# Attention pass: new placement of the front-end units within each TensorE slot, with the ScalarE read order adapted

A Trainium2 kernel in raw Bass, reviewed for correctness before it was run.

## The reference

~~~python
import numpy as np
import jax
import jax.numpy as jnp
def _softmax(x, axis=-1):
    return jax.nn.softmax(x, axis=axis)
def _gelu(x):
    return jax.nn.gelu(x, approximate=True)
def _silu(x):
    return jax.nn.silu(x)
def _sigmoid(x):
    return jax.nn.sigmoid(x)
def _layernorm(x, axis=-1, eps=1e-05):
    m = jnp.mean(x, axis=axis, keepdims=True)
    v = jnp.var(x, axis=axis, keepdims=True)
    return (x - m) / jnp.sqrt(v + eps)
def _scatter_add(tgt, idx, src, axis=0):
    return tgt.at[idx].add(src)
def _segment_sum(src, seg, n):
    return jax.ops.segment_sum(src, seg, n)
kernel_name = 'mk_lm_tower_d1_tok_ids1024_r4_81d992'
def setup_inputs(seed: int=0):
    np.random.seed(seed)
    _w = jnp.asarray
    def _rec_inputs():
        import jax
        import jax.numpy as jnp
        _rk = jax.random.key(seed)
        x = jax.random.randint(jax.random.fold_in(_rk, 1), (64, 128), 0, 12564, jnp.int32)
        return x
    x = _rec_inputs()
    def _L0_tok_setup():
        import jax, jax.numpy as jnp
        import numpy as np
        BVS = 262144
        BD = 64
        MD = 256
        B, T = (4, 2048)
        SRC_VOCAB = 50257
        key = jax.random.key(seed)
        k_ids, k_emb, k_proj = jax.random.split(key, 3)
        ids = jax.random.randint(k_ids, (B, T), 0, SRC_VOCAB, dtype=jnp.int64 if jax.config.jax_enable_x64 else jnp.int32).astype(jnp.int32)
        emb_weight = jax.random.normal(k_emb, (BVS, BD), dtype=jnp.float32) * 0.02
        proj_weight = jax.random.normal(k_proj, (MD, BD), dtype=jnp.float32) * 0.02
        scale = jnp.float32(0.05)
        return {'ids': ids, 'emb_weight': emb_weight, 'proj_weight': proj_weight, 'scale': scale}
    _L0_tok_all = _L0_tok_setup()
    _L0_tok_in = {k: v for k, v in _L0_tok_all.items() if k in ('emb_weight', 'proj_weight', 'scale')}
    del _L0_tok_all
    def _L0_attn_setup():
        import jax, jax.numpy as jnp
        import numpy as np
        DIM = 256
        HEADS = 8
        DIM_QK = 64
        MAX_POS = 10
        SCALE = DIM_QK ** (-0.5)
        key = jax.random.key(seed)
        ks = jax.random.split(key, 6)
        b, n = (4, 512)
        x = jax.random.normal(ks[0], (b, n, DIM), dtype=jnp.float32)
        mask = jnp.ones((b, n), dtype=bool)
        s = DIM ** (-0.5)
        W_qk = jax.random.normal(ks[1], (DIM, DIM_QK * HEADS * 2), dtype=jnp.float32) * s
        W_v = jax.random.normal(ks[2], (DIM, DIM), dtype=jnp.float32) * s
        W_out = jax.random.normal(ks[3], (DIM, DIM), dtype=jnp.float32) * s
        b_out = jnp.zeros((DIM,), dtype=jnp.float32)
        conv = jax.random.normal(ks[4], (HEADS, 2 * MAX_POS + 1), dtype=jnp.float32) * 0.02
        return {'x': x, 'mask': mask, 'W_qk': W_qk, 'W_v': W_v, 'W_out': W_out, 'b_out': b_out, 'conv': conv}
    _L0_attn_all = _L0_attn_setup()
    _L0_attn_in = {k: v for k, v in _L0_attn_all.items() if k in ('mask', 'W_qk', 'W_v', 'W_out', 'b_out', 'conv')}
    del _L0_attn_all
    def _L0_ffn_setup():
        import jax, jax.numpy as jnp
        import numpy as np
        BLOCK = 32
        W_BITS = 4
        ACT_BITS = 16
        def act_qdq(x):
            qmax = 2.0 ** (ACT_BITS - 1) - 1.0
            scale = jnp.maximum(jnp.max(jnp.abs(x)) / qmax, 1e-12)
            return jnp.clip(jnp.round(x / scale), -qmax - 1.0, qmax) * scale
        def fixed_qdq_u16(x):
            scale = 1.0 / 65536.0
            return jnp.clip(jnp.round(x / scale), 0.0, 65535.0) * scale
        def lpbq_dequant(w):
            O, I = w.shape
            qmax = 2.0 ** (W_BITS - 1) - 1.0
            wb = w.reshape(O, I // BLOCK, BLOCK)
            s = jnp.maximum(jnp.max(jnp.abs(wb), axis=-1, keepdims=True) / qmax, 1e-12)
            wq = jnp.clip(jnp.round(wb / s), -qmax - 1.0, qmax) * s
            return wq.reshape(O, I)
        key = jax.random.key(seed)
        k1, k2, k3, k4 = jax.random.split(key, 4)
        B, S, H, I = (2, 1024, 256, 768)
        x = jax.random.normal(k1, (B, S, H), jnp.float32)
        w_gate = jax.random.normal(k2, (I, H), jnp.float32) * 0.02
        w_up = jax.random.normal(k3, (I, H), jnp.float32) * 0.02
        w_down = jax.random.normal(k4, (H, I), jnp.float32) * 0.02
        return {'x': x, 'w_gate': w_gate, 'w_up': w_up, 'w_down': w_down}
    _L0_ffn_all = _L0_ffn_setup()
    _L0_ffn_in = {k: v for k, v in _L0_ffn_all.items() if k in ('w_gate', 'w_up', 'w_down')}
    del _L0_ffn_all
    return {'x': x, 'L0_tok_emb_weight': _L0_tok_in['emb_weight'], 'L0_tok_proj_weight': _L0_tok_in['proj_weight'], 'L0_tok_scale': _L0_tok_in['scale'], 'L0_attn_mask': _L0_attn_in['mask'], 'L0_attn_W_qk': _L0_attn_in['W_qk'], 'L0_attn_W_v': _L0_attn_in['W_v'], 'L0_attn_W_out': _L0_attn_in['W_out'], 'L0_attn_b_out': _L0_attn_in['b_out'], 'L0_attn_conv': _L0_attn_in['conv'], 'L0_ffn_w_gate': _L0_ffn_in['w_gate'], 'L0_ffn_w_up': _L0_ffn_in['w_up'], 'L0_ffn_w_down': _L0_ffn_in['w_down']}
def reference(x, L0_tok_emb_weight, L0_tok_proj_weight, L0_tok_scale, L0_attn_mask, L0_attn_W_qk, L0_attn_W_v, L0_attn_W_out, L0_attn_b_out, L0_attn_conv, L0_ffn_w_gate, L0_ffn_w_up, L0_ffn_w_down):
    import jax
    import jax.numpy as jnp
    def _L0_tok_ref(ids, emb_weight, proj_weight, scale):
        import jax, jax.numpy as jnp
        import numpy as np
        BVS = 262144
        BD = 64
        MD = 256
        B, T = (4, 2048)
        SRC_VOCAB = 50257
        bvs = emb_weight.shape[0]
        t = ids.astype(jnp.int32)
        mod = jnp.int32(bvs - 1)
        mixed = jnp.int32(36313) * t[..., 1:] ^ jnp.int32(27191) * t[..., :-1]
        o_rest = jnp.mod(mixed, mod)
        o_first = jnp.full(t.shape[:-1] + (1,), mod, dtype=jnp.int32)
        o = jnp.concatenate([o_first, o_rest], axis=-1)
        h = emb_weight[o]
        h = jnp.einsum('btd,md->btm', h, proj_weight)
        return h * scale.astype(h.dtype)
    def _L0_attn_ref(x, mask, W_qk, W_v, W_out, b_out, conv):
        import jax, jax.numpy as jnp
        import numpy as np
        DIM = 256
        HEADS = 8
        DIM_QK = 64
        MAX_POS = 10
        SCALE = DIM_QK ** (-0.5)
        b, n, _ = x.shape
        h, dqk = (HEADS, DIM_QK)
        dv = DIM // h
        qk = x @ W_qk
        q, k = jnp.split(qk, 2, axis=-1)
        v = x @ W_v
        q = q.reshape(b, n, h, dqk).transpose(0, 2, 1, 3)
        k = k.reshape(b, n, h, dqk).transpose(0, 2, 1, 3)
        v = v.reshape(b, n, h, dv).transpose(0, 2, 1, 3)
        dots = jnp.einsum('bhid,bhjd->bhij', q, k) * SCALE
        seq = jnp.arange(n)
        dist = jnp.clip(seq[None, :] - seq[:, None], -MAX_POS, MAX_POS) + MAX_POS
        bias = conv[:, dist]
        attn = jax.nn.softmax(dots + bias[None], axis=-1)
        out = jnp.einsum('bhij,bhjd->bhid', attn, v)
        out = out.transpose(0, 2, 1, 3).reshape(b, n, h * dv)
        return out @ W_out + b_out
    def _L0_ffn_ref(x, w_gate, w_up, w_down):
        import jax, jax.numpy as jnp
        import numpy as np
        BLOCK = 32
        W_BITS = 4
        ACT_BITS = 16
        def act_qdq(x):
            qmax = 2.0 ** (ACT_BITS - 1) - 1.0
            scale = jnp.maximum(jnp.max(jnp.abs(x)) / qmax, 1e-12)
            return jnp.clip(jnp.round(x / scale), -qmax - 1.0, qmax) * scale
        def fixed_qdq_u16(x):
            scale = 1.0 / 65536.0
            return jnp.clip(jnp.round(x / scale), 0.0, 65535.0) * scale
        def lpbq_dequant(w):
            O, I = w.shape
            qmax = 2.0 ** (W_BITS - 1) - 1.0
            wb = w.reshape(O, I // BLOCK, BLOCK)
            s = jnp.maximum(jnp.max(jnp.abs(wb), axis=-1, keepdims=True) / qmax, 1e-12)
            wq = jnp.clip(jnp.round(wb / s), -qmax - 1.0, qmax) * s
            return wq.reshape(O, I)
        x = act_qdq(x)
        up = act_qdq(x @ lpbq_dequant(w_up).T)
        gate = act_qdq(x @ lpbq_dequant(w_gate).T)
        sig = fixed_qdq_u16(jax.nn.sigmoid(gate))
        gate = act_qdq(gate * sig)
        o = act_qdq(gate * up)
        return o @ lpbq_dequant(w_down).T
    h = _L0_tok_ref(x, L0_tok_emb_weight, L0_tok_proj_weight, L0_tok_scale)
    h = h + _L0_attn_ref(_layernorm(h, axis=-1), L0_attn_mask, L0_attn_W_qk, L0_attn_W_v, L0_attn_W_out, L0_attn_b_out, L0_attn_conv)
    h = h + _L0_ffn_ref(_layernorm(h, axis=-1), L0_ffn_w_gate, L0_ffn_w_up, L0_ffn_w_down)
    return h
_drawn_inputs = setup_inputs
def setup_inputs(seed=0):
    import zlib
    import numpy as np
    out = dict(_drawn_inputs(seed))
    spreads = {'L0_attn_b_out': (0.0, 0.1)}
    factors = {'L0_attn_W_qk': 30.26, 'L0_attn_conv': 64.0}
    for name, (base, spread) in spreads.items():
        noise = np.random.default_rng([zlib.crc32(name.encode()), seed]).standard_normal(out[name].shape)
        drawn = base * np.exp(spread * noise) if base else spread * noise
        out[name] = jnp.asarray(drawn.astype(out[name].dtype))
    for name, factor in factors.items():
        out[name] = (out[name] * factor).astype(out[name].dtype)
    return out
~~~

## The kernel before

This version passed the check below.

Parts that the change does not touch are left out, as marked.

~~~python
from contextlib import ExitStack
import concourse.bass as bass
from concourse import mybir
ALU = mybir.AluOpType
ACT = mybir.ActivationFunctionType
F32 = mybir.dt.float32
F16 = mybir.dt.float16
I32 = mybir.dt.int32
U32 = mybir.dt.uint32
I16 = mybir.dt.int16
U16 = mybir.dt.uint16
AX_X = mybir.AxisListType.X
RMAX = bass.bass_isa.ReduceOp.max
P = 128
NSEQ = 64
GS = 4
NG = NSEQ // GS
GT = GS * P
VOC = 262144
ED = 64
DM = 256
DT = DM // P
H = 8
HP = H // 2
DV = DM // H
MAXPOS = 10
FF = 768
FT = FF // P
CT = 3
NCH = FT // CT
NB = 4
CW = CT * GT
WBLK = 32
EPS = 1e-5
QMAX = 32767.0
TINY = 1e-12
HASH_A, HASH_B = 36313, 27191
HASH_BITS = 18
SC_E = 2.0 ** 10
SC_P = 2.0 ** 10
SC_X = 2.0 ** 6
SC_G = 2.0 ** 6
SC_V = 2.0 ** 10
SC_O = 2.0 ** 8
SC_WO = 2.0 ** 8
SC_W = 2.0 ** 10
QK_SCALE = 64.0 ** -0.5
def build(nc, x, emb, proj, scale, w_qk, w_v, w_out, b_out, conv, w_gate, w_up, w_down, out):
    with ExitStack() as keep:
        def sb(name, shape, dt):
            return keep.enter_context(nc.sbuf_tensor(name, shape, dt))
# ... lines 52 to 61 left out
        with ExitStack() as attn:
            def sba(name, shape, dt):
                return attn.enter_context(nc.sbuf_tensor(name, shape, dt))
# ... lines 65 to 78 left out
            W = FF * DM // P
            free = t["big"][:, NSEQ * DM * 2:]
            a["raw"] = [free[:, 2 * i * W:2 * (i + 1) * W].bitcast(F32) for i in range(3)]
            a["levels"] = free[:, 6 * W:7 * W]
            a["steps"] = sba("steps", [P, 3, FF * DM // P // WBLK], F32)
            a["inv_steps"] = sba("inv_steps", [P, 3, FF * DM // P // WBLK], F32)
            a["quant"] = attn.enter_context(nc.semaphore("quant"))
# ... lines 86 to 88 left out
def prepare(nc, t, a, x, emb, proj, scale, w_qk, w_v, w_out, b_out, conv, w_gate, w_up, w_down):
    with ExitStack() as ctx:
        def sb(name, shape, dt):
            return ctx.enter_context(nc.sbuf_tensor(name, shape, dt))
        def sem(name):
            return ctx.enter_context(nc.semaphore(name))
# ... lines 95 to 116 left out
        scale_s = sb("scale_s", [P, 1], F32)
        raw = a["raw"]
        window_d = nc.dram_tensor("window_scratch", [P, 2 * P * H], F32, kind="Internal").ap()
        ps_a = ctx.enter_context(nc.psum_tensor("ps_a", [P, 512], F32))
        ps_b = ctx.enter_context(nc.psum_tensor("ps_b", [P, 512], F32))
        ps_m = ctx.enter_context(nc.psum_tensor("ps_m", [P, ED], F32))
        ps_ge = ctx.enter_context(nc.psum_tensor("ps_ge", [P, 512], F32))
        ps_go = ctx.enter_context(nc.psum_tensor("ps_go", [P, 512], F32))
        ps_w = ctx.enter_context(nc.psum_tensor("ps_w", [P, 2, 512], F32))
# ... lines 126 to 144 left out
        def _(sp):
# ... lines 146 to 150 left out
            for i, (w, tiles) in enumerate(((w_up, FT), (w_gate, FT), (w_down, DT))):
                sp.dma_start(raw[i][:, :].rearrange("p (t n) -> p t n", t=tiles),
                             w.rearrange("(t p) n -> p t n", p=P)).then_inc(ffw_in[i], 16)
            sp.wait_ge(windowed, 3)
# ... lines 155 to 167 left out
        def _(pool):
# ... lines 169 to 183 left out
            for n in range(2 * GS):
                pool.indirect_dma_start(a["emb_rows"][:, n // GS, n % GS, :], None, emb,
                                        bass.IndirectOffsetOnAxis(ap=rows[:, n:n + 1], axis=0)).then_inc(gathered, 16)
            pool.wait_ge(gathered, 16 * 2 * GS)
# ... lines 188 to 207 left out
        def _(dve):
# ... lines 209 to 211 left out
            dve.wait_ge(hashing, 2)
            dve.tensor_scalar(low_bits[:, :], mixed[:, :], VOC - 1, None, ALU.bitwise_and).then_inc(hashing, 1)
            dve.tensor_scalar(high_bits[:, :], mixed[:, :], HASH_BITS, None, ALU.arith_shift_right).then_inc(hashing, 1)
            dve.wait_ge(hashing, 4)
            dve.tensor_tensor(bucket[:, :], low_bits[:, :], high_bits[:, :], ALU.add).then_inc(hashing, 1)
# ... lines 217 to 234 left out
            dve.wait_ge(attn_in, 48)
            dve.tensor_scalar(a["wo"][:, 0, :, :], wo_s[:, :, :], SC_WO, None, ALU.mult).then_inc(fold, 1)
            dve.wait_ge(fold, 3)
            dve.scalar_tensor_tensor(a["wo"][:, 1, :, :], wo_s[:, :, :], SC_WO, a["wo"][:, 0, :, :],
# ... lines 239 to 243 left out
            for hl, parity in ((0, 0), (0, 1)):
                ps = (ps_ge, ps_go)[parity][:, 0:HP * ED].rearrange("p (c d) -> p c d", d=ED)
                dve.tensor_scalar(a["g"][:, 0, :, parity * ED:(parity + 1) * ED], ps,
                                  SC_G * QK_SCALE, None, ALU.mult).then_inc(fold, 1)
            dve.wait_ge(fold, 6)
            for parity in range(2):
# ... lines 250 to 254 left out
            for k, (w, ps, sc) in enumerate(((a["mv"], ps_w[:, 0, 0:DM], SC_V), (a["pt"], ps_w[:, 1, 0:DM], SC_P))):
                dve.tensor_scalar(w[:, 0, :], ps, sc, None, ALU.mult).then_inc(fold, 1)
                dve.wait_ge(fold, 9 + 2 * k)
                dve.scalar_tensor_tensor(w[:, 1, :], ps, sc, w[:, 0, :], ALU.mult, ALU.subtract).then_inc(fold, 1)
# ... lines 259 to 289 left out
def quantise(dve, a, i):
    NB = FF * DM // P // WBLK
    quant, steps, inv_steps = a["quant"], a["steps"], a["inv_steps"]
    blocks = a["raw"][i][:, :].rearrange("p (b k) -> p b k", k=WBLK)
    lv = a["levels"][:, :].rearrange("p (b k) -> p b k", k=WBLK)
    def block_steps():
# ... lines 296 to 317 left out
def attention(nc, t, a, emb, h2):
    with ExitStack() as ctx:
        def sb(name, shape, dt):
            return ctx.enter_context(nc.sbuf_tensor(name, shape, dt))
        def sem(name):
            return ctx.enter_context(nc.semaphore(name))
# ... lines 324 to 349 left out
        ps_f = ctx.enter_context(nc.psum_tensor("ps_front", [P, 2, 512], F32))
        ps_s = ctx.enter_context(nc.psum_tensor("ps_scores", [P, 2, 512], F32))
        ps_p = ctx.enter_context(nc.psum_tensor("ps_probs", [P, 2, 512], F32))
        ps_o = ctx.enter_context(nc.psum_tensor("ps_o", [P, 512], F32))
        ps_y = ctx.enter_context(nc.psum_tensor("ps_y", [P, 512], F32))
# ... lines 355 to 392 left out
        block = ctx.enter_context(nc.Block())
        V0, V1, NORMAL_SPLIT, NORMAL_WHOLE, RAW, H0, H1, Q0, Q1, Q2, Q3 = units = list(range(11))
        UNITS = len(units)
        def units_of(g):
            if g == -2:
                return [RAW, H0, H1]
            if g == -1:
                return [NORMAL_SPLIT, NORMAL_WHOLE, Q0, Q1, Q2, Q3, RAW, H0, H1]
            if g == NG - 2:
                return [k for k in units if k not in (RAW, H0, H1)]
            return [V0, V1] if g == NG - 1 else units
        def before(g, k):
            if not isinstance(g, int):
                return g * UNITS + (len(units_of(-2)) + len(units_of(-1)) + k)
            return sum(len(units_of(e)) for e in range(-2, g)) + units_of(g).index(k)
        def grouped(eng, front0, slot):
            front0()
# ... lines 410 to 420 left out
        def _(pe):
            def unit_ready(g, k):
                mine = units_of(g) if isinstance(g, int) else units
                other_bank = k != mine[0] and (mine[mine.index(k) - 1] - k) % 2
                wait(pe, front_read, before(g, k) - (1 if other_bank else 0))
            def turn_raw(G):
                pe.wait_ge(e_split, G * 2 + 2)
                unit_ready(G - 2, RAW)
                for s in range(GS):
                    last = pe.transpose(ps_f[:, RAW % 2, 0:GT // 2].bitcast(F16)[:, s * P:(s + 1) * P], e_hl[:, s, :],
                                        a["ident16"][:, :])
                last.then_inc(front_done, 1)
            def project_raw(G, k):
                if k == H0:
                    pe.wait_ge(front_read, before(G - 2, RAW) + 1)
                unit_ready(G - 2, k)
                for s in (2 * (k - H0), 2 * (k - H0) + 1):
                    for hl in range(2):
                        last = pe.matmul(ps_f[:, k % 2, s % 2 * DM:(s % 2 + 1) * DM], eT_hl[:, s * P:(s + 1) * P],
                                         a["pt"][:, hl, :], start=hl == 0, stop=hl == 1)
                last.then_inc(front_done, 1)
            def turn_normal_split(G):
                pe.wait_ge(x_split, G * 3 + 3)
                unit_ready(G - 1, NORMAL_SPLIT)
                for s in range(GS):
                    last = pe.transpose(ps_f[:, NORMAL_SPLIT % 2, 0:GT // 2].bitcast(F16)[:, s * P:(s + 1) * P],
                                        x_hl[:, s, :], a["ident16"][:, :])
                last.then_inc(front_done, 1)
            def turn_normal_whole(G):
                unit_ready(G - 1, NORMAL_WHOLE)
                for s in range(GS):
                    last = pe.transpose(ps_f[:, NORMAL_WHOLE % 2, s * P:(s + 1) * P],
                                        x_dup[:, s, :, :].rearrange("p u d -> p (u d)"), t["ident32"][:, :])
                last.then_inc(front_done, 1)
            def queries(G, pair):
                k = Q0 + pair
                unit_ready(G - 1, k)
                if pair == 0:
                    pe.wait_ge(front_read, before(G - 1, NORMAL_SPLIT) + 1)
                for hl in range(2):
                    last = pe.matmul(ps_f[:, k % 2, :], a["g"][:, hl, pair, :], xT_hl[:, :], start=hl == 0, stop=hl == 1)
                last.then_inc(front_done, 1)
            def values(G, k):
                unit_ready(G, k)
                for s in (2 * k, 2 * k + 1):
                    for hl in range(2):
                        last = pe.matmul(ps_f[:, k % 2, s % 2 * DM:(s % 2 + 1) * DM], xT_hl[:, s * P:(s + 1) * P],
                                         a["mv"][:, hl, :], start=hl == 0, stop=hl == 1)
                last.then_inc(front_done, 1)
            def front_units(g, s):
                nxt, raw = is_seq((g + 1) * GS), is_seq((g + 2) * GS)
                if s == 0 and is_seq(g * GS):
                    return [lambda: values(g, V0), lambda: values(g, V1)]
                if s == 1 and nxt:
                    return [lambda: turn_normal_split(g + 1), lambda: turn_normal_whole(g + 1)] + (
                        [lambda: turn_raw(g + 2)] if raw else [])
                if s == 2 and nxt:
                    return ([lambda: project_raw(g + 2, H0), lambda: project_raw(g + 2, H1)] if raw else []) + [
                        lambda: queries(g + 1, 0)]
                if s == 3 and nxt:
                    return [lambda: queries(g + 1, 1), lambda: queries(g + 1, 2), lambda: queries(g + 1, 3)]
                return []
            def slot(g, s, par):
                n = g * GS + s
                front = front_units(g, s)
                if is_seq(n):
                    if s == 0:
                        pe.wait_ge(front_read, before(g - 1, Q3) + 1)
                    wait(pe, biased, n)
                    for pair in range(HP):
                        for parity in range(2):
                            r = slice(parity * ED, (parity + 1) * ED)
                            last = pe.matmul(ps_s[:, parity, pair * P:(pair + 1) * P], qT[r, par, pair, s * P:(s + 1) * P],
                                             xT[r, par, s * P:(s + 1) * P], start=True, stop=True)
                    last.then_inc(scores, 1)
                if is_seq(n - 2):
                    pe.wait_ge(o_normed, n - 1)
                    wait(pe, h2_done, n - 2)
                    for k in range(DT):
                        last = pe.transpose(ps_y[:, k * P:(k + 1) * P],
                                            o_s[:, s % 2, :, :].rearrange("p h d -> p (h d)")[:, k * P:(k + 1) * P],
                                            t["ident32"][:, :])
                    last.then_inc(o_turned, 1)
                if front:
                    front[0]()
                if is_seq(n - 1):
                    b = (s + 1) % 2
                    pe.wait_ge(exped, n)
                    wait(pe, p_copied, n - 1)
                    for q in range(H):
                        last = pe.transpose(ps_p[:, q // HP, q % HP * P:(q % HP + 1) * P], lg[:, b, q, :], t["ident32"][:, :])
                    last.then_inc(p_turned, 1)
                if len(front) > 1:
                    front[1]()
                if is_seq(n - 2):
                    pe.wait_ge(o_high, n - 1)
                    pe.wait_ge(o_low, n - 1)
                    terms = [(k, xh, wh) for k in range(DT) for xh, wh in ((0, 0), (1, 0), (0, 1))]
                    for i, (k, xh, wh) in enumerate(terms):
                        last = pe.matmul(ps_y[:, DM:2 * DM], oT_hl[:, s % 2, xh, k * P:(k + 1) * P], a["wo"][:, wh, k, :],
                                         start=i == 0, stop=i == len(terms) - 1)
                    last.then_inc(projected, 1)
                if len(front) > 2:
                    front[2]()
                if is_seq(n - 1):
                    if s == 1:
                        pe.wait_ge(front_read, before(g, V1) + 1)
                    pe.wait_ge(p_copied, n)
                    wait(pe, o_normed, n - 1)
                    for q in range(H):
                        h = 2 * (q % HP) + q // HP
                        last = pe.matmul(ps_o[:, h * (DV + 1):(h + 1) * (DV + 1)], pT[:, b, q, :],
                                         v_aug[:, par if s else 1 - par, (s - 1) % GS, h, :], start=True, stop=True)
                    last.then_inc(mixed, 1)
            pe.wait_ge(ones_set, 1)
            def turn_weights(n):
                i, j = n // 3, n % 3
                pe.wait_ge(a["quant"], 5 * i + 5)
                wait(pe, ffw_low, n - 1)
                for q in range(4):
                    if i < 2:
                        kt, ot = (4 * j + q) // FT, (4 * j + q) % FT
                        src = a["raw"][i][:, ot * DM + kt * P:ot * DM + (kt + 1) * P]
                    else:
                        kt, ot = (4 * j + q) // DT, (4 * j + q) % DT
                        src = a["raw"][i][:, ot * FF + kt * P:ot * FF + (kt + 1) * P]
                    last = pe.transpose(ps_p[:, n % 2, q * P:(q + 1) * P], src, t["ident32"][:, :])
                last.then_inc(ffw_turned, 1)
            def front0():
                turn_raw(0)
                turn_weights(0)
                turn_weights(1)
                project_raw(0, H0)
                project_raw(0, H1)
                turn_weights(2)
                turn_normal_split(0)
                turn_normal_whole(0)
                for pair in range(HP):
                    queries(0, pair)
                turn_raw(1)
                for n in range(3, 6):
                    turn_weights(n)
                project_raw(1, H0)
                project_raw(1, H1)
                for n in range(6, 9):
                    turn_weights(n)
                pe.wait_ge(ffw_low, 9)
            grouped(pe, front0, slot)
        @block.scalar
        def _(act):
            def unit(g, k):
                act.wait_ge(front_done, before(g, k) + 1)
            def copy_raw(G):
                unit(G - 2, RAW)
                act.copy(eT_hl[:, :], ps_f[:, RAW % 2, 0:GT // 2].bitcast(F16)).then_inc(front_read, 1)
            def copy_h(G, k):
                if k == H0:
                    wait(act, residual, G)
                    wait(act, stats1, G * 2)
                unit(G - 2, k)
                act.mul(h_res[:, 2 * (k - H0):2 * (k - H0) + 2, :], ps_f[:, k % 2, :].rearrange("p (s f) -> p s f", f=DM),
                        a["h_scale"][:, 0:1]).then_inc(front_read, 1)
            def copy_normal_split(G):
                unit(G - 1, NORMAL_SPLIT)
                act.copy(xT_hl[:, :], ps_f[:, NORMAL_SPLIT % 2, 0:GT // 2].bitcast(F16)).then_inc(front_read, 1)
            def copy_normal_whole(G, par):
                unit(G - 1, NORMAL_WHOLE)
                wait(act, scores, (G - 1) * GS)
                act.mul(xT[:, par, :], ps_f[:, NORMAL_WHOLE % 2, :], 1.0 / SC_X).then_inc(front_read, 1)
            def copy_queries(G, par, pair):
                k = Q0 + pair
                unit(G - 1, k)
                act.mul(qT[:, par, pair, :], ps_f[:, k % 2, :], 1.0 / (SC_X * SC_G)).then_inc(front_read, 1)
            def copy_values(G, par, k):
                if k == V0:
                    wait(act, mixed, (G - 1) * GS)
                unit(G, k)
                act.mul(v_aug[:, par, 2 * k:2 * k + 2, :, 0:DV].rearrange("p s h d -> p (s h) d"),
                        ps_f[:, k % 2, :].rearrange("p (h d) -> p h d", d=DV),
                        1.0 / (SC_X * SC_V)).then_inc(front_read, 1)
            def front_units(g, s, par):
                nxt, raw = is_seq((g + 1) * GS), is_seq((g + 2) * GS)
                if s == 0 and is_seq(g * GS):
                    return [lambda: copy_values(g, par, V0), lambda: copy_values(g, par, V1)]
                if s == 1 and nxt:
                    return [lambda: copy_normal_split(g + 1), lambda: copy_normal_whole(g + 1, 1 - par)] + (
                        [lambda: copy_raw(g + 2)] if raw else [])
                if s == 2 and nxt:
                    return ([lambda: copy_h(g + 2, H0), lambda: copy_h(g + 2, H1)] if raw else []) + [
                        lambda: copy_queries(g + 1, 1 - par, 0)]
                if s == 3 and nxt:
                    return [lambda: copy_queries(g + 1, 1 - par, 1), lambda: copy_queries(g + 1, 1 - par, 2),
                            lambda: copy_queries(g + 1, 1 - par, 3)]
                return []
            def slot(g, s, par):
                n = g * GS + s
                front = front_units(g, s, par)
                if is_seq(n - 1):
                    b = (s + 1) % 2
                    act.wait_ge(shifted, n)
                    act.activation(lg[:, b, :, :], lg[:, b, :, :], ACT.Exp).then_inc(exped, 1)
                if is_seq(n - 2):
                    act.wait_ge(o_turned, n - 1)
                    wait(act, projected, n - 3)
                    act.mul(oT_hl[:, s % 2, 0, :], ps_y[:, 0:DM], SC_O).then_inc(o_high, 1)
                if front:
                    front[0]()
                if is_seq(n - 1):
                    act.wait_ge(p_turned, n)
                    wait(act, mixed, n - 2)
                    act.copy(pT[:, b, :, :].rearrange("p (u q) j -> p u (q j)", u=2), ps_p[:, :, :]).then_inc(p_copied, 1)
                for unit_read in front[1:]:
                    unit_read()
                if is_seq(n - 4):
                    act.wait_ge(aggr2, n - 3)
                    wait(act, dev_maxed, n - 5)
                    act.activation(dev[:, s % 2, :], h2[:, n - 4, :], ACT.Identity, bias=mv2[:, s % GS, 0:1],
                                   scale=-1.0).then_inc(dev_done, 1)
            def front0():
                copy_raw(0)
                high_weights(0)
                high_weights(1)
                copy_h(0, H0)
                copy_h(0, H1)
                high_weights(2)
                copy_normal_split(0)
                copy_normal_whole(0, 0)
                for pair in range(HP):
                    copy_queries(0, 0, pair)
                copy_raw(1)
                for n in range(3, 6):
                    high_weights(n)
                copy_h(1, H0)
                copy_h(1, H1)
                for n in range(6, 9):
                    high_weights(n)
            def high_weights(n):
                act.wait_ge(ffw_turned, n + 1)
                act.activation(transposed(t, n // 3, n % 3, 0), ps_p[:, n % 2, :], ACT.Copy, scale=SC_W).then_inc(ffw_high, 1)
            grouped(act, front0, slot)
        @block.gpsimd
        def _(pool):
            pool.memset(v_aug[:, :, :, :, DV:DV + 1].rearrange("p b s h u -> p (b s h u)"), 1.0).then_inc(ones_set, 1)
            def rstd_of_h(G):
                pool.wait_ge(stats1, G * 2 + 2)
                pool.tensor_tensor(var1[:, :], mv1[:, :, 1], a["eps"][:, :], ALU.add).then_inc(rstd_step, 1)
                pool.wait_ge(rstd_step, G * 3 + 1)
                pool.tensor_tensor(rstd1[:, :], var1[:, :], a["minus_half"][:, :], ALU.pow).then_inc(rstd_step, 1)
                pool.wait_ge(rstd_step, G * 3 + 2)
                wait(pool, x_split, G * 3)
                pool.tensor_tensor(rs1[:, :], rstd1[:, :], a["x_scale"][:, 0:1].to_broadcast([P, GS]), ALU.mult).then_inc(rstd_step, 1)
            def copy_row_numbers(G, par):
                wait(pool, gathered[par], gathered_count(G - 2, par))
                pool.wait_ge(x_split, (G - 2) * 3 + 3)
                pool.sem_inc(carried, 1)
# ... lines 676 to 678 left out
            def gather(par, s):
                pool.indirect_dma_start(a["emb_rows"][:, par, s, :], None, emb,
                                        bass.IndirectOffsetOnAxis(ap=row_numbers[:, par, s:s + 1], axis=0)).then_inc(gathered[par], 16)
            def add_bias(G):
                pool.wait_ge(front_read, before(G - 2, H1) + 1)
                pool.tensor_tensor(h2[:, bass.ts(G, GS), :], h_res[:, :, :],
                                   a["bout"][:, :].unsqueeze(1).to_broadcast([P, GS, DM]), ALU.add).then_inc(residual, 1)
# ... lines 686 to 719 left out
        def _(dve):
            def split_raw(G, par):
                wait(dve, gathered[par], gathered_count(G, par))
                rows = a["emb_rows"][:, par, :, :]
                if not (isinstance(G, int) and G == 0):
                    dve.wait_ge(front_done, before(G - 3, RAW) + 1)
                dve.tensor_scalar(e_hl[:, :, 0:ED], rows, SC_E, None, ALU.mult).then_inc(e_split, 1)
                dve.wait_ge(e_split, G * 2 + 1)
                dve.scalar_tensor_tensor(e_hl[:, :, ED:2 * ED], rows, SC_E, e_hl[:, :, 0:ED],
                                         ALU.mult, ALU.subtract).then_inc(e_split, 1)
            def stats_h(G):
                dve.wait_ge(front_read, before(G - 2, H1) + 1)
                for s in range(GS):
                    last = dve.bn_stats(bn6[:, s, :], h_res[:, s, :])
# ... lines 734 to 843 left out
def feed_forward(nc, t, h2, out):
    with ExitStack() as ctx:
        c = {}
        for name in ("s_x", "k_x", "s_gate", "s_up", "k_gate", "k_up", "s_p", "k_p", "k_o", "s_y"):
            c[name] = ctx.enter_context(nc.sbuf_tensor(name, [P, 1], F32))[:, :]
        h2_d = nc.dram_tensor("h2_scratch", [P, NSEQ * DM], F32, kind="Internal").ap()
        qu_d = nc.dram_tensor("qu_scratch", [P, NG * NCH * CW], I16, kind="Internal").ap()
        amax = ctx.enter_context(nc.sbuf_tensor("amax", [P, 4], F32))
        acc = ctx.enter_context(nc.sbuf_tensor("acc", [P, 2], F32))
        acc2 = ctx.enter_context(nc.sbuf_tensor("acc2", [P, 2], F32))
        a_tok = ctx.enter_context(nc.sbuf_tensor("a_tok", [P, NSEQ], F32))
        xq = ctx.enter_context(nc.sbuf_tensor("xq_hl", [P, 2, DT, NSEQ * P], F16))
# ... lines 856 to 860 left out
        down = {"qu": parts[0].bitcast(I16).rearrange("p (b n) -> p b n", b=NB),
# ... lines 862 to 864 left out
                "loaded": [ctx.enter_context(nc.semaphore(f"d_loaded{i}")) for i in range(NB)]}
# ... lines 866 to 872 left out
def input_scale(nc, ctx, t, c, a_tok):
    tok = ctx.enter_context(nc.sbuf_tensor("x_tok", [P, NSEQ], F32))
    mx = ctx.enter_context(nc.sbuf_tensor("x_mx", [P, 1], F32))
    gx = ctx.enter_context(nc.sbuf_tensor("x_gx", [P, 1], F32))
    step = ctx.enter_context(nc.semaphore("x_step"))
    reduced = ctx.enter_context(nc.semaphore("x_reduced"))
# ... lines 879 to 882 left out
    def dve_part(dve):
# ... lines 884 to 890 left out
        dve.wait_ge(step, 4)
        dve.tensor_scalar(a_tok[:, :], rstd[:, :], c["k_x"], None, ALU.mult).then_inc(step, 1)
        dve.wait_ge(step, 5)
    return pool_part, dve_part
def gate_up_scales(nc, ctx, c, amax):
    mx = ctx.enter_context(nc.sbuf_tensor("ug_mx", [P, 2], F32))
    gx = ctx.enter_context(nc.sbuf_tensor("ug_gx", [P, 2], F32))
    sx = ctx.enter_context(nc.sbuf_tensor("ug_sx", [P, 1], F32))
    inv = ctx.enter_context(nc.sbuf_tensor("ug_inv", [P, 2], F32))
    step = ctx.enter_context(nc.semaphore("ug_step"))
    reduced = ctx.enter_context(nc.semaphore("ug_reduced"))
# ... lines 902 to 904 left out
    def dve_part(dve):
        dve.tensor_scalar(sx[:, :], c["s_x"], 1.0 / SC_W, None, ALU.mult).then_inc(step, 1)
        dve.tensor_reduce(mx[:, :], amax[:, :].rearrange("p (w c) -> p w c", w=2), AX_X, ALU.max).then_inc(step, 1)
        dve.wait_ge(reduced, 1)
# ... lines 909 to 912 left out
        for i, s in enumerate(("s_up", "s_gate")):
            dve.tensor_scalar(c[s], c[s], TINY, None, ALU.max).then_inc(step, 1)
        dve.wait_ge(step, 6)
        for i, s in enumerate(("s_up", "s_gate")):
            dve.reciprocal(inv[:, i:i + 1], c[s]).then_inc(step, 1)
        dve.wait_ge(step, 8)
        for i, k in enumerate(("k_up", "k_gate")):
            dve.tensor_scalar(c[k], inv[:, i:i + 1], sx[:, :], None, ALU.mult).then_inc(step, 1)
    return pool_part, dve_part, (step, 10)
def product_scale(nc, ctx, c, acc, sa, sb_, factor, s_out, k_out, divide=1.0):
    names = ("gx", "unit", "sc", "inv")
    gx, unit, sc, inv = (ctx.enter_context(nc.sbuf_tensor(f"{s_out}_{n}", [P, 1], F32))[:, :] for n in names)
    step = ctx.enter_context(nc.semaphore(f"{s_out}_step"))
    reduced = ctx.enter_context(nc.semaphore(f"{s_out}_reduced"))
    def pool_part(pool):
        pool.partition_all_reduce(gx, acc[:, 1:2], P, RMAX).then_inc(reduced, 1)
    def dve_part(dve):
        if sb_ is None:
            dve.tensor_scalar(unit, c[sa], factor, None, ALU.mult).then_inc(step, 1)
        else:
            dve.tensor_scalar(unit, c[sa], c[sb_], None, ALU.mult).then_inc(step, 1)
        dve.wait_ge(step, 1)
        dve.wait_ge(reduced, 1)
        dve.tensor_scalar(sc, gx, unit, 1.0 / QMAX, ALU.mult, ALU.mult).then_inc(step, 1)
        dve.wait_ge(step, 2)
        dve.tensor_scalar(sc, sc, TINY, None, ALU.max).then_inc(step, 1)
        dve.wait_ge(step, 3)
        dve.reciprocal(inv, sc).then_inc(step, 1)
        dve.tensor_scalar(c[s_out], sc, 1.0 / divide, None, ALU.mult).then_inc(step, 1)
        dve.wait_ge(step, 5)
        dve.tensor_scalar(c[k_out], inv, unit, None, ALU.mult).then_inc(step, 1)
        dve.wait_ge(step, 6)
    return pool_part, dve_part
def chunk_products(pe, ps, w, ch, xq, tok):
    for f in range(CT):
        cols = slice((ch * CT + f) * P, (ch * CT + f + 1) * P)
        terms = [(k, wh, xh) for k in range(DT) for wh, xh in ((0, 0), (0, 1), (1, 0))]
        for i, (k, wh, xh) in enumerate(terms):
            last = pe.matmul(ps[:, f, :], w[:, wh, k, cols], xq[:, xh, k, tok], start=i == 0, stop=i == len(terms) - 1)
    return last
def pass_max(nc, t, c, h2, a_tok, xq, amax, h2_d):
    with ExitStack() as ctx:
        def sb(name, shape, dt):
            return ctx.enter_context(nc.sbuf_tensor(name, shape, dt))
        def sem(name):
            return ctx.enter_context(nc.semaphore(name))
# ... lines 959 to 961 left out
        ps_x = ctx.enter_context(nc.psum_tensor("ps_x", [P, DT, 512], F32))
        ps_c = [ctx.enter_context(nc.psum_tensor(f"ps_c{i}", [P, CT, 512], F32)) for i in range(2)]
# ... lines 964 to 1008 left out
        def _(act):
# ... lines 1010 to 1013 left out
            round_(0)
            groups(act, lambda g, more: more and round_(g + 1))
        @block.vector
        def _(dve):
# ... lines 1018 to 1049 left out
def pass_gate(nc, t, c, xq, amax, acc):
    with ExitStack() as ctx:
        def sb(name, shape, dt):
            return ctx.enter_context(nc.sbuf_tensor(name, shape, dt))
        def sem(name):
            return ctx.enter_context(nc.semaphore(name))
# ... lines 1056 to 1059 left out
        ps_c = [ctx.enter_context(nc.psum_tensor(f"ps_g{i}", [P, CT, 512], F32)) for i in range(2)]
# ... lines 1061 to 1113 left out
        def _(dve):
            scale_on_dve(dve)
            def magnitude(m, ch):
                chunk = big[:, bass.ts(m, CW)]
                dve.wait_ge(quantised, m + 1)
                wait(dve, magged, m)
                dve.tensor_scalar(neg[:, :], chunk, -1.0, None, ALU.mult).then_inc(negated, 1)
                dve.wait_ge(negated, m + 1)
                if not (isinstance(m, int) and m == 0):
                    dve.wait_ge(sig_q, m)
                dve.tensor_tensor(mag[:, ch, :], chunk, neg[:, :], ALU.max).then_inc(magged, 1)
            def reduce(m, ch):
                dve.tensor_tensor_reduce(mag[:, ch, :], mag[:, ch, :], qs[:, ch, :], 1.0,
                                         0.0 if isinstance(m, int) and m == 0 else acc[:, 1 - ch:2 - ch],
                                         ALU.mult, ALU.max, acc[:, ch:ch + 1]).then_inc(maxed, 1)
            def group(g):
# ... lines 1130 to 1142 left out
def pass_up(nc, t, c, xq, acc_gate, acc, qu_d, load):
    with ExitStack() as ctx:
        def sb(name, shape, dt):
            return ctx.enter_context(nc.sbuf_tensor(name, shape, dt))
        def sem(name):
            return ctx.enter_context(nc.semaphore(name))
# ... lines 1149 to 1153 left out
        ps_c = [ctx.enter_context(nc.psum_tensor(f"ps_u{i}", [P, CT, 512], F32)) for i in range(2)]
# ... lines 1155 to 1164 left out
        saved = [sem(f"u_saved{i}") for i in range(2)]
        scale_on_pool, scale_on_dve = product_scale(nc, ctx, c, acc_gate, "s_gate", None, 1.0 / 65536.0, "s_p", "k_p")
        block = ctx.enter_context(nc.Block())
        big = t["big"]
# ... lines 1169 to 1226 left out
        def _(dve):
# ... lines 1228 to 1231 left out
            def reduce(m, ch):
                dve.tensor_tensor_reduce(mag_u[:, ch, :], mag_g[:, ch, :], mag_u[:, ch, :], 1.0,
                                         0.0 if isinstance(m, int) and m == 0 else acc[:, 1 - ch:2 - ch],
                                         ALU.mult, ALU.max, acc[:, ch:ch + 1]).then_inc(maxed, 1)
            def group(g):
                for ch in range(NCH):
# ... lines 1238 to 1246 left out
                    wait(dve, mag_up, m)
                    dve.tensor_scalar(mag_g[:, ch, :], chunk, -1.0, None, ALU.mult).then_inc(negated, 1)
                    if not (isinstance(m, int) and m == 0):
                        reduce(m - 1, 1 - ch)
# ... lines 1251 to 1256 left out
def pass_down(nc, t, c, acc_product, down, load, out):
    with ExitStack() as ctx:
        def sb(name, shape, dt):
            return ctx.enter_context(nc.sbuf_tensor(name, shape, dt))
        def sem(name):
            return ctx.enter_context(nc.semaphore(name))
        qu, res, y, qo, loaded = (down[k] for k in ("qu", "res", "y", "qo", "loaded"))
        o_hl = sb("d_o_hl", [P, 2, 2, CW * NCH], F16)
        ps_d = [ctx.enter_context(nc.psum_tensor(f"ps_d{i}", [P, 2, 512], F32)) for i in range(2)]
# ... lines 1266 to 1298 left out
        def _(dve):
# ... lines 1300 to 1316 left out
            def group(g, b, r):
                quantise(g, b, r)
                split(g, b)
                if not (isinstance(g, int) and g == 0):
                    finish(g - 1, (b - 1) % NB, r if b else r - 1)
            for g in range(NB + 1):
                group(g, g % NB, g // NB)
            with dve.Fori(1, NG // NB - 1) as r:
                for b in range(1, NB + 1):
                    group(r * NB + b, b % NB, r if b < NB else r + 1)
            for g in range(NG - NB + 1, NG):
                group(g, g % NB, g // NB)
# ... lines 1329 to 1338 left out
        def _(pe):
            def group(g, b, r):
# ... lines 1341 to 1343 left out
                for s in range(GS):
                    for i, (k, xh, wh) in enumerate(terms):
                        last = pe.matmul(ps_d[b % 2][:, s // 2, s % 2 * DM:(s % 2 + 1) * DM],
                                         o_hl[:, b % 2, xh, k * GT + s * P:k * GT + (s + 1) * P], t["wdown"][:, wh, k, :],
                                         start=i == 0, stop=i == len(terms) - 1)
                last.then_inc(products, 1)
            rounds(pe, group)
_INS = ["x", "L0_tok_emb_weight", "L0_tok_proj_weight", "L0_tok_scale", "L0_attn_W_qk", "L0_attn_W_v",
        "L0_attn_W_out", "L0_attn_b_out", "L0_attn_conv", "L0_ffn_w_gate", "L0_ffn_w_up", "L0_ffn_w_down"]
def kernel(**inputs):
# ... lines 1354 to 1359 left out
    for name in _INS:
# ... lines 1361 to 1364 left out
        args.append(nc.dram_tensor(f"in_{name}", v.shape, _mybir.dt.from_np(v.dtype), kind="ExternalInput").ap())
    out = nc.dram_tensor("out_h", (NSEQ, P, DM), F32, kind="ExternalOutput").ap()
# ... lines 1367 to 1370 left out
~~~

## The change

Each attention slot on TensorE interleaves up to three front-end units (values, transposes, raw projections, queries) with the score, transpose, output-projection and mixing work of sequences already in flight. The change gives each unit a fixed position, using `None` for an empty one. It moves the values units one position later, and issues the third unit halfway through the eight mixing matmuls, so that TensorE has independent work between the two halves. ScalarE's list for slot 0 and its guard on the first position are adapted to match.

~~~diff
--- before.py
+++ after.py
@@ -469,18 +469,18 @@
                 last.then_inc(front_done, 1)
             def front_units(g, s):
                 nxt, raw = is_seq((g + 1) * GS), is_seq((g + 2) * GS)
                 if s == 0 and is_seq(g * GS):
-                    return [lambda: values(g, V0), lambda: values(g, V1)]
+                    return [None, lambda: values(g, V0), lambda: values(g, V1)]
                 if s == 1 and nxt:
-                    return [lambda: turn_normal_split(g + 1), lambda: turn_normal_whole(g + 1)] + (
-                        [lambda: turn_raw(g + 2)] if raw else [])
+                    return [lambda: turn_normal_split(g + 1), lambda: turn_normal_whole(g + 1),
+                            (lambda: turn_raw(g + 2)) if raw else None]
                 if s == 2 and nxt:
-                    return ([lambda: project_raw(g + 2, H0), lambda: project_raw(g + 2, H1)] if raw else []) + [
-                        lambda: queries(g + 1, 0)]
+                    return [(lambda: project_raw(g + 2, H0)) if raw else None,
+                            (lambda: project_raw(g + 2, H1)) if raw else None, lambda: queries(g + 1, 0)]
                 if s == 3 and nxt:
                     return [lambda: queries(g + 1, 1), lambda: queries(g + 1, 2), lambda: queries(g + 1, 3)]
-                return []
+                return [None] * 3
             def slot(g, s, par):
                 n = g * GS + s
                 front = front_units(g, s)
                 if is_seq(n):
@@ -500,18 +500,18 @@
                         last = pe.transpose(ps_y[:, k * P:(k + 1) * P],
                                             o_s[:, s % 2, :, :].rearrange("p h d -> p (h d)")[:, k * P:(k + 1) * P],
                                             t["ident32"][:, :])
                     last.then_inc(o_turned, 1)
-                if front:
+                if front[0]:
                     front[0]()
                 if is_seq(n - 1):
                     b = (s + 1) % 2
                     pe.wait_ge(exped, n)
                     wait(pe, p_copied, n - 1)
                     for q in range(H):
                         last = pe.transpose(ps_p[:, q // HP, q % HP * P:(q % HP + 1) * P], lg[:, b, q, :], t["ident32"][:, :])
                     last.then_inc(p_turned, 1)
-                if len(front) > 1:
+                if front[1]:
                     front[1]()
                 if is_seq(n - 2):
                     pe.wait_ge(o_high, n - 1)
                     pe.wait_ge(o_low, n - 1)
@@ -519,20 +519,22 @@
                     for i, (k, xh, wh) in enumerate(terms):
                         last = pe.matmul(ps_y[:, DM:2 * DM], oT_hl[:, s % 2, xh, k * P:(k + 1) * P], a["wo"][:, wh, k, :],
                                          start=i == 0, stop=i == len(terms) - 1)
                     last.then_inc(projected, 1)
-                if len(front) > 2:
-                    front[2]()
                 if is_seq(n - 1):
                     if s == 1:
                         pe.wait_ge(front_read, before(g, V1) + 1)
                     pe.wait_ge(p_copied, n)
                     wait(pe, o_normed, n - 1)
                     for q in range(H):
+                        if q == H // 2 and front[2]:
+                            front[2]()
                         h = 2 * (q % HP) + q // HP
                         last = pe.matmul(ps_o[:, h * (DV + 1):(h + 1) * (DV + 1)], pT[:, b, q, :],
                                          v_aug[:, par if s else 1 - par, (s - 1) % GS, h, :], start=True, stop=True)
                     last.then_inc(mixed, 1)
+                elif front[2]:
+                    front[2]()
             pe.wait_ge(ones_set, 1)
             def turn_weights(n):
                 i, j = n // 3, n % 3
                 pe.wait_ge(a["quant"], 5 * i + 5)
@@ -600,9 +602,9 @@
                         1.0 / (SC_X * SC_V)).then_inc(front_read, 1)
             def front_units(g, s, par):
                 nxt, raw = is_seq((g + 1) * GS), is_seq((g + 2) * GS)
                 if s == 0 and is_seq(g * GS):
-                    return [lambda: copy_values(g, par, V0), lambda: copy_values(g, par, V1)]
+                    return [None, lambda: copy_values(g, par, V0), lambda: copy_values(g, par, V1)]
                 if s == 1 and nxt:
                     return [lambda: copy_normal_split(g + 1), lambda: copy_normal_whole(g + 1, 1 - par)] + (
                         [lambda: copy_raw(g + 2)] if raw else [])
                 if s == 2 and nxt:
@@ -622,9 +624,9 @@
                 if is_seq(n - 2):
                     act.wait_ge(o_turned, n - 1)
                     wait(act, projected, n - 3)
                     act.mul(oT_hl[:, s % 2, 0, :], ps_y[:, 0:DM], SC_O).then_inc(o_high, 1)
-                if front:
+                if front and front[0]:
                     front[0]()
                 if is_seq(n - 1):
                     act.wait_ge(p_turned, n)
                     wait(act, mixed, n - 2)
~~~

## The check

The check is the build for the chip, then a run in the instruction-level simulator with its race detector on. The run must end, and the outputs must be finite and agree with the reference within bounds. The ways it can end:

A. it passes
B. a data race: two accesses to the same memory (SBUF, PSUM or DRAM) that nothing orders, a PSUM bank conflict among them
C. a semaphore race: a wait that different increments can meet, or an increment or clear that is not ordered with a wait and can change what the wait sees
D. deadlock or hang: instructions wait on each other for ever, whether the build finds the cycle, the simulator stops, or the run times out
E. NaN or inf turns up in an output or on the way
F. wrong values: finite, but they differ from the reference by more than the check allows
G. a read of memory that was never written or still holds another tile's data, or an access out of bounds
H. the build refuses the kernel: no space, an operand or instruction that the hardware rules do not allow, or a check of the builder such as low-precision accumulation
I. the chip stops the program with an error

## The review, before the run

**What moves.** On TensorE, position 0 precedes the `p_turned` transposes and position 1 follows them. Position 2 now sits inside the mixing loop at `q == H // 2`, after `pe.wait_ge(p_copied, n)`. On ScalarE, `front[0]` runs before the copy that increments `p_copied`, and `front[1:]` runs after it. So a unit that TensorE issues at position 2 must be read by ScalarE from `front[1:]`. If it is read from `front[0]`, the two engines wait on each other.

**Checked and found safe**
- PSUM: the inserted unit writes `ps_f` and the mixing matmuls write `ps_o`. Each mixing matmul is its own `start=True, stop=True` group on its own columns, so the split disturbs no accumulation.
- `last`: each front function has its own local, and `mixed` still goes on the slot's final matmul. Increment counts are unchanged.
- No sequence to mix (n = 0): `elif front[2]` still issues V1.
- Slot 0: TensorE issues V0 after `p_turned` and V1 mid-mix. ScalarE has `[None, V0, V1]`, so both reads follow `p_copied`. `unit_ready` for V1 needs only units before V0 to be read.
- `v_aug`: slot 0 mixes from half `1 - par` while V0 and V1 fill `par`. Slot 1 waits `before(g, V1) + 1` before mixing.
- `xT_hl`: it is overwritten only after the NORMAL_SPLIT `front_done`, which TensorE reaches after V1 in program order.
- Slot 1: positions 0, 1, 2 are split, whole, raw. ScalarE reads the last two after `p_copied`. Without a raw unit its list simply ends earlier.
- Slot 2 with `raw` true: H0, H1, Q0 against `copy_h`, `copy_h`, `copy_queries` at the same indices.
- Slot 3: three queries on both sides.
- Empty lists: ScalarE's `if front and front[0]` tolerates `[]`, and TensorE gets `[None] * 3`.

**Least trusted place: slot 2 with `raw` false.** TensorE now returns `[None, None, queries]`. ScalarE's line is unchanged: `([lambda: copy_h(g + 2, H0), lambda: copy_h(g + 2, H1)] if raw else []) + [lambda: copy_queries(g + 1, 1 - par, 0)]`. Its list therefore has one element, and Q0 is `front[0]`.

This happens once, at g = NG − 2 = 14. There (g+1)·4 = 60 is a sequence and (g+2)·4 = 64 is not. `units_of(NG - 2)` drops RAW, H0 and H1 for the same reason.

The counts at g = 14, s = 2, n = 58:
- `before(14, Q0)` = 3 + 9 + 14·11 + 4 = 170.
- ScalarE does the exp and `o_high`, then enters `front[0]`. `copy_queries` waits for `front_done >= 171`, while only 170 units have been issued.
- TensorE skips positions 0 and 1, finishes the `p_turned` transposes and the projection, and reaches `pe.wait_ge(p_copied, n)` with n = 58. The count is 57.
- The 58th `p_copied` comes from the ScalarE copy just after `front[0]`. The 171st `front_done` comes from `queries(15, 0)`, four mixing matmuls past TensorE's wait.

Neither engine can move, and no other engine increments either semaphore. Before the change, TensorE's list was also the one-element `[queries]`, issued at position 0 ahead of the `p_copied` wait, so the pair matched.

Groups 0 to 13 have `raw` true and run normally, so the stop comes late in the attention pass. Nothing in those groups removes an ordering, so an earlier race report is unlikely. No arithmetic or layout changes, so wrong values are not the first concern.

A fix pads ScalarE's list for this case with two `None` entries and skips them in `front[1:]`, or restores position 0 for Q0 on TensorE when `raw` is false.

Chances: A 3%, B 1%, C 1%, D 93%, E 0.5%, F 0.5%, G 0.5%, H 0.5%, I 0%.

Forecast: D

## The result

The version deadlocked.

~~~text
DeadlockException: Deadlock detected!
simulate(): machine quiescent with 8 timeline(s) still parked — deadlock:
  core 0 I-1852: parked on SemWait { wait: SyncWait { sync_type: semaphore, id: 134, ant_name: Some("p_copied"), wait_mode: sem_ge_imm, wait_value: Some(58), wait_reg: None }, receive_overhead_ns: 12 }
  core 0 I-2762: parked on SemWait { wait: SyncWait { sync_type: semaphore, id: 122, ant_name: Some("front_done"), wait_mode: sem_ge_imm, wait_value: Some(171), wait_reg: None }, receive_overhead_ns: 8 }
  core 0 I-2764: parked on DeviceAcquire { device: Engine { engine: Activation, component: WAIT_STAGE }, role: OTHER, parts: DeviceParts { mask: 65535, mode: 0 } }
  core 0 I-3252: parked on SemWait { wait: SyncWait { sync_type: semaphore, id: 130, ant_name: Some("maxed"), wait_mode: sem_ge_imm, wait_value: Some(60), wait_reg: None }, receive_overhead_ns: 35 }
  core 0 I-3254: parked on DeviceAcquire { device: Engine { engine: Pool, component: WAIT_STAGE }, role: OTHER, parts: DeviceParts { mask: 65535, mode: 0 } }
  core 0 I-4192: parked on SemWait { wait: SyncWait { sync_type: semaphore, id: 135, ant_name: Some("mixed"), wait_mode: sem_ge_imm, wait_value: Some(58), wait_reg: None }, receive_overhead_ns: 7 }
  core 0 I-4195: parked on DeviceAcquire { device: Engine { engine: DVE, component: WAIT_STAGE }, role: OTHER, parts: DeviceParts { mask: 65535, mode: 0 } }
  core 0 I-4353: parked on SemWait { wait: SyncWait { sync_type: semaphore, id: 97, ant_name: Some("barrier_Pool_Activation_PE_DVE_SP_release"), wait_mode: sem_ge_imm, wait_value: Some(1), wait_reg: None }, receive_overhead_ns: 0 }
  Core 0: ACT waits for PE, PE waits for ACT.
  The program has branches, so an instruction said to be still to come may never run.
  Core 0: ACT is stuck at I-2762 (Activation, kernel.py:595): front_done (Sem122) is 170 and must be >= 171. PE I-1860 (Matmult, kernel.py:461) would add 1, but comes 7 instructions after I-1852, where PE is stuck; 5 more instructions would add to it.
  Core 0: PE is stuck at I-1852 (EventSemaphore, just before kernel.py:532): p_copied (Sem134) is 57 and must be >= 58. ACT I-2765 (TensorCopy, kernel.py:633) would add 1, but comes 2 instructions after I-2762, where ACT is stuck; 6 more instructions would add to it.
  Core 0: DVE is stuck at I-4192 (Reciprocal, kernel.py:770): mixed (Sem135) is 57 and must be >= 58. PE I-1864 (Matmult, kernel.py:532) would add 1, but comes 11 instructions after I-1852, where PE is stuck; 6 more instructions would add to it.
[cut]
~~~

## The repair

A later version passed the same check. Against the failing version:

~~~diff
--- before.py
+++ after.py
@@ -602,19 +602,19 @@
                         1.0 / (SC_X * SC_V)).then_inc(front_read, 1)
             def front_units(g, s, par):
                 nxt, raw = is_seq((g + 1) * GS), is_seq((g + 2) * GS)
                 if s == 0 and is_seq(g * GS):
                     return [None, lambda: copy_values(g, par, V0), lambda: copy_values(g, par, V1)]
                 if s == 1 and nxt:
                     return [lambda: copy_normal_split(g + 1), lambda: copy_normal_whole(g + 1, 1 - par)] + (
                         [lambda: copy_raw(g + 2)] if raw else [])
                 if s == 2 and nxt:
-                    return ([lambda: copy_h(g + 2, H0), lambda: copy_h(g + 2, H1)] if raw else []) + [
+                    return ([lambda: copy_h(g + 2, H0), lambda: copy_h(g + 2, H1)] if raw else [None]) + [
                         lambda: copy_queries(g + 1, 1 - par, 0)]
                 if s == 3 and nxt:
                     return [lambda: copy_queries(g + 1, 1 - par, 1), lambda: copy_queries(g + 1, 1 - par, 2),
                             lambda: copy_queries(g + 1, 1 - par, 3)]
                 return []
             def slot(g, s, par):
                 n = g * GS + s
                 front = front_units(g, s, par)
                 if is_seq(n - 1):
~~~

## Why

**The fault.** TensorE and ScalarE each walk a list of front-end units, and a position in the list decides where a unit stands relative to the `p_copied` handshake. On ScalarE, `front[0]` runs before the copy that increments `p_copied`, and `front[1:]` runs after it. On TensorE, the change moves `front[2]` from before `pe.wait_ge(p_copied, n)` to the middle of the mixing loop, which is after that wait.

For slot 2 with `raw` false, TensorE's new list puts `queries(g + 1, 0)` at index 2. ScalarE's line was left as `([...] if raw else []) + [lambda: copy_queries(g + 1, 1 - par, 0)]`, so the matching read is at index 0. Before the change TensorE's list had a single element too, and both engines used position 0.

**Where it happens.** With 64 sequences and `GS` = 4, a next group without a raw group after it exists only at g = 14. Slot 2 is then n = 58.
- `before(14, Q0)` is 3 + 9 + 14·11 + 4 = 170, so `copy_queries` waits for `front_done` >= 171.
- `p_copied` rises once per slot from n = 1, so after slot 57 it is 57.

**Code order in that slot.**
- ScalarE: the exp, `o_high`, then `front[0]` with its wait for `front_done` >= 171. Two instructions later comes the copy into `pT` that would make `p_copied` 58.
- TensorE: the `p_turned` transposes, the output projection, then the wait for `p_copied` >= 58. After it come four mixing matmuls and then `queries(15, 0)`, whose last matmul would make `front_done` 171.

The increment that each engine waits for stands behind the other engine's own wait. The tool reports exactly this: `front_done (Sem122) is 170 and must be >= 171`, `p_copied (Sem134) is 57 and must be >= 58`, and `ACT waits for PE, PE waits for ACT`. DVE's wait for `mixed` >= 58 is a consequence, because TensorE's final mixing matmul of the slot supplies that increment.

**The repair.** Its one changed line replaces `[]` with `[None]` when `raw` is false. ScalarE's list becomes `[None, copy_queries]`. The guard `if front and front[0]` skips the first entry, and `copy_queries` is called from `front[1:]`, after `p_copied` has risen. TensorE then passes its wait, issues `queries(15, 0)` and raises `front_done` to 171, which frees ScalarE's read.

This removes the cycle rather than hiding it, since no wait is dropped and no count changes. One `None` is enough because `front[1:]` is an ordered list on one side of the copy. A second `None` would be called by the unguarded loop `for unit_read in front[1:]`.

The repaired version passed, so the rest of the change is sound under this check: the moved V0 and V1, the split mixing loop and the `elif`.

**What is not settled.** Pool is also parked, to judge by the neighbouring instruction ids on `maxed` >= 60. The producer of `maxed` in this pass lies in lines left out, so its exact link to the cycle is not shown, though the passing repair shows that it needed no cure of its own.

## On a chip

Yes: two instruction streams would wait on each other's semaphores for ever, so the run would end in an execute timeout. This rests on the code's order of waits and increments and on the Trainium skill's "Debugging Trainium Hangs", which names unsatisfiable semaphore waits as a usual cause of kernel hangs; it was not run on a chip.

## The review in hindsight

The review was right in letter, place and numbers. The deciding step was to state the rule first, that a unit issued by TensorE at position 2 must be read from ScalarE's `front[1:]`, and then to compare both lists for each slot with `raw` true and with `raw` false. That led to g = 14, n = 58 and to the two waits for 171 and 58, which the tool printed.

The suggested padding is slightly heavier than needed. The review asked for two `None` entries and a skip in `front[1:]`, but one entry in the first position suffices, as the repair shows, and leaves that loop alone.

The statement that no other engine increments either semaphore went beyond the printed lines, since parts of the Pool and DVE programs are left out. The tool's message that the two engines wait on each other agrees with it, and the further increments it counts, 5 for `front_done` and 6 for `p_copied`, are as many as the printed TensorE and ScalarE code still has to give.

## What to carry to other kernels

When two engines walk parallel lists of work, treat each position as a place relative to every handshake between them, and compare the lists entry by entry for each branch, the shortened ones at the last groups included. When one engine's unit moves across a wait, find the matching unit on the other engine and check on which side of the matching increment it now stands. A loop body that works in the steady state proves nothing about the one group where an optional unit drops out. There, write down both engines' order and the next semaphore values.
